# A change to a kernel

A Trainium2 kernel in Tile. Each change is traced through the code before it is run; then its result is given, and at the end why.

## The inputs

From the reference program:

~~~python
kernel_name = 'mk_gnn_ffn_d2_gnn_r8_5fb8da'
~~~

The reference program's inputs, by name, type and shape:

~~~text
x: float32 [6250, 256]
src: int32 [100000]
dst: int32 [100000]
L0_gnn_weight: float32 [256, 256]
L0_gnn_attn_l: float32 [4, 64]
L0_gnn_attn_r: float32 [4, 64]
L0_ffn_router_w1: float32 [256, 128]
L0_ffn_router_b1: float32 [128]
L0_ffn_router_w2: float32 [128, 6]
L0_ffn_router_b2: float32 [6]
L0_ffn_expert_w1: float32 [6, 256, 256]
L0_ffn_expert_b1: float32 [6, 256]
L0_ffn_expert_w2: float32 [6, 256, 256]
L0_ffn_expert_b2: float32 [6, 256]
L0_ffn_expert_w3: float32 [6, 256, 256]
L0_ffn_expert_b3: float32 [6, 256]
L1_gnn_W: float32 [256, 256]
L1_gnn_att_src: float32 [4, 64]
L1_gnn_att_dst: float32 [4, 64]
L1_gnn_bias: float32 [256]
L1_ffn_Wg: float32 [256, 8]
L1_ffn_bg: float32 [8]
L1_ffn_W1: float32 [8, 256, 1024]
L1_ffn_b1: float32 [8, 1024]
L1_ffn_W2: float32 [8, 1024, 256]
L1_ffn_b2: float32 [8, 256]
~~~

## The kernel

This version passes the check below. Parts that the changes do not touch are left out, as marked.

~~~python
from contextlib import ExitStack
from functools import partial
import concourse.bass as bass
import concourse.tile as tile
from concourse import mybir
from concourse._compat import with_exitstack
from concourse.masks import make_identity
F32 = mybir.dt.float32
BF16 = mybir.dt.bfloat16
I32 = mybir.dt.int32
AF = mybir.ActivationFunctionType
OP = mybir.AluOpType
# ... lines 13 to 26 left out
def gnn_moe_kernel(ctx: ExitStack, tc: tile.TileContext, a: dict, out: bass.AP):
# ... lines 28 to 30 left out
    NE = src.shape[0]
# ... lines 32 to 86 left out
    before = keep.tile([P, P], F32, name="before")
    nc.vector.tensor_scalar(before, iota_f, pos, None, op0=OP.is_gt)
    def order(ep, ps, wp):
# ... lines 90 to 98 left out
        nc.vector.scalar_tensor_tensor(lo, hi, -float(P), first, op0=OP.mult, op1=OP.add)
# ... lines 100 to 115 left out
        nc.vector.tensor_tensor_scan(run[:, 1:], hist, zero, 0.0, OP.add, OP.add)
# ... lines 117 to 123 left out
        nc.vector.tensor_scalar(at[:, 0, :NT], pc[:, :NT], -1.0, 0.0, op0=OP.add, op1=OP.max)
# ... lines 125 to 127 left out
        for g in range(0, NT, 7):
            wv = wp.tile([P, 7, P], F32, name=f"win{g}")
            wins.append((g, wv))
            for t in range(7):
                nc.gpsimd.indirect_dma_start(
                    out=wv[:, t, :], out_offset=None, in_=up_d[:, :],
                    in_offset=bass.IndirectOffsetOnAxis(ap=row_i[:, g + t : g + t + 1], axis=0),
                )
        yield "wait"
        for g, wv in wins:
            nc.vector.tensor_tensor(wv, wv, w_row[:, g : g + 7, None].to_broadcast([P, 7, P]), OP.is_lt)
            nc.vector.tensor_reduce(at[:, 1, g : g + 7], wv, AX.X, OP.add)
# ... lines 140 to 159 left out
        nc.vector.scalar_tensor_tensor(meta[:, :, 1], at[:, 0, :NT], float(P), at[:, 1, :NT], op0=OP.mult, op1=OP.add)
        nc.vector.scalar_tensor_tensor(meta[:, :, 2], dif[:, 0, :], float(P), dif[:, 1, :], op0=OP.mult, op1=OP.add)
        yield None
        kind = ep.tile([P, NT], F32, name="kind")
        nc.vector.tensor_scalar(kind, meta[:, :, 2], -1.0, float(TOP), op0=OP.mult, op1=OP.add)
# ... lines 165 to 188 left out
        nc.vector.tensor_tensor_scan(tot[:, 1, :], tot[:, 0, :], zero[:, :BINS], 0.0, OP.add, OP.add)
        nc.vector.tensor_sub(tot[:, 1, :], tot[:, 1, :], tot[:, 0, :])
        rank = ep.tile([P, NT], F32, name="rank_n")
        for g in range(0, NT, 7):
# ... lines 193 to 201 left out
            nc.vector.tensor_reduce(rank[:, g : g + 7], pl, AX.X, OP.add)
# ... lines 203 to 205 left out
        def put(t):
            i = nc.gpsimd.indirect_dma_start(
                out=meta_d[:, :], out_offset=bass.IndirectOffsetOnAxis(ap=rank_i[:, t : t + 1], axis=0),
                in_=meta[:, t, :], in_offset=None,
# ... lines 210 to 213 left out
    def sources(ep):
# ... lines 215 to 222 left out
        def take(t):
            nc.gpsimd.indirect_dma_start(
                out=idx[:, OFFS[t] : OFFS[t + 1]], out_offset=None, in_=flat,
                in_offset=bass.IndirectOffsetOnAxis(ap=start_i[:, t : t + 1], axis=0),
            )
        return [partial(take, t) for t in range(NT)]
    def room(ep, ps, bad):
# ... lines 230 to 242 left out
        nc.vector.tensor_reduce(fast, pb[:, :2], AX.X, OP.add)
        nc.vector.tensor_single_scalar(fast, fast, 0.0, op=OP.is_equal)
        ng = ep.tile([1, 1], F32, name="ng")
        nc.vector.tensor_scalar(ng, fast[0:1, :], -float(NT), float(NT), op0=OP.mult, op1=OP.add)
# ... lines 247 to 249 left out
    def edges(ep, self_):
        rows, rows_i = {}, {}
        full, part = NE // P, NE % P
        last = full // P
        rest = full - last * P
        for name, v, pad in (("dst", dst, -1), ("src", src, 0)):
# ... lines 256 to 263 left out
            if part:
                nc.sync.dma_start(
                    r[rest : rest + 1, last, :part],
# ... lines 267 to 313 left out
    def ranges(ep, ps, f):
# ... lines 315 to 321 left out
        nc.vector.tensor_scalar(down, up, -1.0, float(NCK * P + 1), op0=OP.mult, op1=OP.add)
# ... lines 323 to 337 left out
        nc.vector.tensor_scalar(ext[:, 1:2], ext[:, 1:2], -1.0, float(NCK * P), op0=OP.mult, op1=OP.add)
# ... lines 339 to 379 left out
    def gat_weight(pool, we, abs_):
        for j, ab in enumerate(abs_):
            pr_ = pool.tile([P, D], F32, name="att_pr", bufs=2)
            for k in range(2):
                nc.vector.tensor_mul(pr_, we[:, k, :D], ab)
                nc.vector.tensor_reduce(
                    we[:, k, D + j * H : D + (j + 1) * H],
                    pr_.rearrange("p (h c) -> p h c", h=H), AX.X, OP.add,
# ... lines 388 to 493 left out
    def takes0(pool, t0_d, a0_d, g, n):
        gt = pool.tile([P, n, D + H], F32, name="gt", bufs=3)
        al = pool.tile([P, n, H], F32, name="al", bufs=3)
        def take(out_t, tab, ids):
            nc.gpsimd.indirect_dma_start(out=out_t, out_offset=None, in_=tab[:, :],
                                         in_offset=bass.IndirectOffsetOnAxis(ap=ids, axis=0))
# ... lines 500 to 513 left out
    def mixed0(pool, q):
        g, n, s, m = q["g"], q["n"], q["s"], q["m"]
        nc.vector.tensor_reduce(m, s, AX.X, OP.add)
# ... lines 517 to 521 left out
        nc.vector.tensor_reduce(tmp, gv.rearrange("p t h c -> p t c h"), AX.X, OP.add)
# ... lines 523 to 541 left out
    class Routed:
        def __init__(self, name, n_e, keep_pool, ids, own=False, spare=None):
# ... lines 544 to 550 left out
            self.part = NT * P + self.n_blocks * NB
            self.parts = dram.tile([2 * self.part, D], F32, name=f"{name}_parts")
# ... lines 553 to 583 left out
            nc.vector.tensor_scalar(self.reg_b, reg, posb, float(self.null_row), op0=OP.add, op1=OP.subtract)
# ... lines 585 to 603 left out
        def choose(self, pool, g, n, rw, sc, pad):
# ... lines 605 to 610 left out
            for i in range(2):
# ... lines 612 to 617 left out
                if i == 0:
                    nc.vector.scalar_tensor_tensor(sc, hot, -BIG, sc, op0=OP.mult, op1=OP.add)
# ... lines 620 to 641 left out
        def place(self, pool, st):
# ... lines 643 to 656 left out
            nc.vector.tensor_reduce(slot_f, hots, AX.X, OP.add)
# ... lines 658 to 661 left out
        def scatters(self, n, rw, slot, pad):
            self.round += 1
            this = self.round
            def one(i, c):
                np_ = NTAIL if pad and i == n - 1 else P
                put = nc.gpsimd.indirect_dma_start(
                    out=self.table[:, :],
                    out_offset=bass.IndirectOffsetOnAxis(ap=slot[:np_, c, i : i + 1], axis=0),
                    in_=rw[:np_, i, :], in_offset=None,
# ... lines 671 to 686 left out
        def listed(self, pool, last):
# ... lines 688 to 697 left out
            nc.vector.tensor_copy(full, ci)
            more = pool.tile([P, n_e], F32, name="more")
            nc.vector.tensor_sub(more, full, self.full)
            end = pool.tile([P, n_e], F32, name="end_n", bufs=3)
            nc.vector.tensor_tensor_scan(end, more, self.zero, self.end[:, n_e - 1 : n_e], OP.add, OP.add)
            start = pool.tile([P, n_e], F32, name="start")
            nc.vector.tensor_sub(start, end, more)
            m = pool.tile([P, n_e], F32, name="hits")
            sel = pool.tile([P, 2, n_e], F32, name="sel")
            nc.vector.tensor_scalar(sel[:, 0, :], start, self.pos, None, op0=OP.is_gt)
            nc.vector.scalar_tensor_tensor(m, end, self.pos, sel[:, 0, :], op0=OP.is_gt, op1=OP.subtract)
            nc.vector.tensor_sub(start, self.full, start)
            nc.vector.scalar_tensor_tensor(start, start, float(NB), self.reg_b, op0=OP.mult, op1=OP.add)
            nc.vector.tensor_mul(sel[:, 1, :], start, m)
            nc.vector.tensor_mul(sel[:, 0, :], self.eid, m)
            got = pool.tile([P, 2], F32, name="got")
            nc.vector.tensor_reduce(got, sel, AX.X, OP.add)
            nc.vector.tensor_add(self.blk, self.blk, got)
            self.full, self.end = full, end
        def written(self, pool, psum):
            pm = psum.tile([P, 2, NB], F32, name="pT", bufs=1 if self.own else 2)
            pl = pm[0:1, :, :P]
            for i in range(2):
                nc.tensor.transpose(pl[:, i, :], self.blk[:, i : i + 1], ident)
            li = pool.tile([1, 2, P], I32, name="li", bufs=6)
            nc.vector.tensor_copy(li, pl)
            return li
        def expert(self, li, j):
            return nc.values_load(li[0:1, 0, j : j + 1], engines=[ET.SP], min_val=0, max_val=self.n_e - 1)
        def fetch(self, pool, li, j, out_bias, upto):
            e = self.expert(li, j)
            r = nc.values_load(li[0:1, 1, j : j + 1], engines=[ET.SP], min_val=0, max_val=self.null_row)
            xr = pool.tile([P, NTB, RW], F32, name="xr", bufs=4)
            rows = nc.sync.dma_start(xr, self.table[bass.ds(r, NB), :].rearrange("(t p) d -> p t d", p=P))
            self.apart(rows, *(f"puts{k}" for k in range(upto + 1, self.round + 1)))
            for k, writer in self.written_by:
                if k <= upto:
                    tc.add_manual_dep(rows.ins, writer.ins.name, mybir.DependencyInfo(
                        mybir.DependencyClass.Sync, mybir.DependencyReason.DATA), reason="the block's rows")
            tc.add_to_no_dep_group(f"{self.name}reads", rows.ins)
            bcol = pool.tile([P, self.n_c + 1], F32, name="bcol", bufs=4)
            nc.sync.dma_start(bcol, self.cols_d[bass.ds(e * P, P), :])
            ob = pool.tile([P, D], F32, name="ob", bufs=4)
            nc.sync.dma_start(ob, out_bias[bass.ds(e, 1), :].rearrange("e d -> (e d)").partition_broadcast(P))
            return e, xr, bcol, ob
        def turned(self, pool, psum, xn):
            pT = psum.tile([P, 2, NB], F32, name="pT", bufs=1 if self.own else 2)
            for i in range(NTB):
                for k in range(2):
                    nc.tensor.transpose(pT[:, k, i * P : (i + 1) * P], xn[:, i, k * P : (k + 1) * P], ident)
            xT = pool.tile([P, 2, NB], F32, name="bxT")
            nc.scalar.copy(xT, pT)
            return xT
        def places(self, pool, xr, bcol, j, tok=None):
            w = pool.tile([P, NTB], F32, name="bw", bufs=4)
            first = pool.tile([P, NTB], F32, name="bfirst", bufs=4)
            nc.vector.tensor_scalar(first, xr[:, :, C_E0], bcol[:, self.n_c : self.n_c + 1], None, op0=OP.is_equal)
            nc.vector.tensor_mul(w, xr[:, :, C_WD], first)
            nc.vector.tensor_add(w, w, xr[:, :, C_W1])
            if tok is None:
                tok = pool.tile([P, NTB], I32, name="btok", bufs=6)
            off = pool.tile([P, NTB], F32, name="boff", bufs=4)
            nc.vector.tensor_scalar(off, xr[:, :, C_TOK], float(NT * P), float(j * NB), op0=OP.is_ge, op1=OP.mult)
            nc.vector.tensor_add(off, off, xr[:, :, C_TOK])
            nc.vector.scalar_tensor_tensor(tok, first, float(self.part), off, op0=OP.mult, op1=OP.add)
            return w, tok, first
        def put(self, pool, b, i, py):
            y = self.drawn(pool, b, i, py)
            self.finish(b, i, y)
            return y, b["tok"][:, i : i + 1]
        def drawn(self, pool, b, i, py):
            y = pool.tile([P, D], F32, name="by", bufs=4 if self.own else 12)
            nc.scalar.activation(y, py, AF.Copy, scale=b["w"][:, i : i + 1])
            return y
        def finish(self, b, i, y):
            w = b["w"][:, i : i + 1]
            nc.vector.scalar_tensor_tensor(y, b["ob"], w, y, op0=OP.mult, op1=OP.add)
            if self.own:
                nc.vector.scalar_tensor_tensor(y, b["xr"][:, i, :D], b["first"][:, i : i + 1], y,
                                               op0=OP.mult, op1=OP.add)
# ... lines 778 to 784 stand in the diff
        def due(self, n_rows, last):
            open_rows = self.n_e * (NB - 1) if self.spare is None else self.spare
            return self.planned if last else max(0, -(-(2 * n_rows - open_rows) // NB))
        def compare(self, due, last):
            n = self.end[0:1, self.n_e - 1 : self.n_e]
            m = self.short[0:1, 1:2] if last else self.short[0:1, 0:1]
            if last:
                nc.vector.tensor_copy(m, n)
            else:
                nc.vector.scalar_tensor_tensor(m, n, float(due), m, op0=OP.is_lt, op1=OP.max)
        def left(self, out_i):
            s = self.short
            nc.vector.tensor_scalar(s[0:1, 0:1], s[0:1, 0:1], -float(self.planned), float(self.planned),
                                    op0=OP.mult, op1=OP.add)
            nc.vector.tensor_tensor(s[0:1, 1:2], s[0:1, 1:2], s[0:1, 0:1], OP.max)
            nc.vector.tensor_copy(out_i, s)
    def prepare0(fp, k):
        NX = a["L0_ffn_expert_w1"].shape[0]
        RH = a["L0_ffn_router_w1"].shape[1]
        k["rows"] = [bias_rows(fp, a["L0_ffn_expert_b1"], "b1"), bias_rows(fp, a["L0_ffn_expert_b2"], "b2"),
                     bias_rows(fp, a["L0_ffn_router_b1"].rearrange("(e h) -> e h", e=1), "rb1")]
        k["rw1"] = rw1 = fp.tile([P, 2, RH], F32, name="rw1")
        nc.scalar.dma_start(rw1, a["L0_ffn_router_w1"].rearrange("(k p) h -> p k h", p=P))
        k["rw2"] = rw2 = fp.tile([P, NX], F32, name="rw2")
        nc.scalar.dma_start(rw2, a["L0_ffn_router_w2"])
        k["rb2"] = rb2 = fp.tile([P, NX], F32, name="rb2")
        bcast_rows(rb2, a["L0_ffn_router_b2"])
        bcast_rows(bias_b, a["L1_gnn_bias"])
        k["we1"], ab1 = gat_load(k["g1w"], a["L1_gnn_W"], (a["L1_gnn_att_src"], a["L1_gnn_att_dst"]))
        yield None
        k["moe"] = moe = Routed("f0", NX, fp, w_row)
        yield None
        bc = fp.tile([P, NX, 4], F32, name="b12c")
        with tc.tile_pool(name="f0cp", bufs=1, space=PSUM) as psum:
            b1c, b2c, k["rb1"] = [bias_columns(fp, psum, r) for r in k["rows"]]
        nc.vector.tensor_copy(bc[:, :, 0:2], b1c.rearrange("p (e m) -> p e m", m=2))
        nc.vector.tensor_copy(bc[:, :, 2:4], b2c.rearrange("p (e m) -> p e m", m=2))
        moe.columns(bc.rearrange("p e m -> p (e m)"))
        yield None
        gat_weight(k["g1w"], k["we1"], ab1)
        yield None
    def ffn0(k0, t0_d, a0_d, late, order_pool):
        NX = a["L0_ffn_expert_w1"].shape[0]
        moe, rw1, rw2, rb1, rb2 = (k0[k] for k in ("moe", "rw1", "rw2", "rb1", "rb2"))
        with tc.tile_pool(name="f0g", bufs=1) as fp, tc.tile_pool(name="f0r", bufs=2) as rp, \
                tc.tile_pool(name="f0w", bufs=4) as wp, tc.tile_pool(name="f0h", bufs=2) as hp, \
                tc.tile_pool(name="g0b", bufs=2) as gp:
            with tc.tile_pool(name="f0p", bufs=2, space=PSUM) as psum:
                small = psum.tile([P, 512], F32, name="rt_small", bufs=1)
                def hidden(q):
                    n = q["n"] * P
                    ph = small[:, : 2 * P]
                    for k in range(2):
                        nc.tensor.matmul(ph[:, :n], rw1[:, k, :], q["xT"][:, k, :n], start=(k == 0), stop=(k == 1))
                    q["rh"] = rh = rp.tile([P, 2 * P], F32, name="rh")
                    nc.scalar.activation(rh[:, :n], ph[:, :n], AF.Relu, bias=rb1)
                def logits(q):
                    n = q["n"]
                    pl = small[:, 256 : 256 + n * NX]
                    for i in range(n):
                        nc.tensor.matmul(pl[:, i * NX : (i + 1) * NX], q["rh"][:, i * P : (i + 1) * P], rw2,
                                         start=True, stop=True)
                def scored(q):
                    n, sc = q["n"], q["sc"]
                    pl = small[:, 256 : 256 + n * NX]
                    nc.vector.tensor_add(sc, pl.rearrange("p (t e) -> p t e", e=NX),
                                         rb2[:, None, :].to_broadcast([P, n, NX]))
                    q["sm"] = m = rp.tile([P, n], F32, name="sm")
                    nc.vector.tensor_reduce(m, sc, AX.X, OP.max)
                    nc.vector.tensor_sub(sc, sc, m[:, :, None].to_broadcast([P, n, NX]))
                    nc.scalar.activation(sc, sc, AF.Exp)
                def softmax(q):
                    n, sc, m = q["n"], q["sc"], q["sm"]
                    nc.vector.tensor_reduce(m, sc, AX.X, OP.add)
                    nc.vector.reciprocal(m, m)
                    nc.vector.tensor_mul(sc, sc, m[:, :, None].to_broadcast([P, n, NX]))
                def normal(q):
                    g, n, rw, mv, rs = q["g"], q["n"], q["rw"], q["mv"], q["rs"]
                    sh = rp.tile([P, n], F32, name="shift")
                    nc.vector.reciprocal(rs, rs)
# ... lines 865 to 897 left out
                    py = psum.tile([P, NTB, D], F32, name="py", bufs=2)
# ... lines 899 to 1013 left out
    def gnn1(moe0, we, bias_b):
# ... lines 1015 to 1017 left out
        with tc.tile_pool(name="g1", bufs=2) as pool, tc.tile_pool(name="g1p", bufs=2, space=PSUM) as psum:
            loads = [(g, min(4, NT - g)) for g in range(0, NT, 4)]
            ys = {}
            def load():
# ... lines 1022 to 1024 left out
                for c in range(2):
                    y = pool.tile([P, 4, D], F32, name=f"yg{c}", bufs=4)
                    r = c * moe0.part + g * P
# ... lines 1028 to 1060 left out
    def gather(pool, tab, t, between):
# ... lines 1062 to 1065 left out
        nc.gpsimd.indirect_dma_start(
            out=own, out_offset=None, in_=tab[:, :],
            in_offset=bass.IndirectOffsetOnAxis(ap=node_i[:, t : t + 1], axis=0),
        )
        gs = []
        for c in range(n_c):
            k0, m = cuts[c], cuts[c + 1] - cuts[c]
            g = pool.tile([P, CH, D + H], F32, name="g", bufs=5)
            for k in range(m):
                o = OFFS[t] + k0 + k
                nc.gpsimd.indirect_dma_start(
                    out=g[:, k, :], out_offset=None, in_=halves(tab),
                    in_offset=bass.IndirectOffsetOnAxis(ap=idx[:, o : o + 1], axis=0),
# ... lines 1079 to 1098 left out
    def shares(pool, weights, q):
        K, lg = q["K"], q["lg"]
        den = pool.tile([P, H], F32, name="den")
        nc.vector.tensor_reduce(den, lg.rearrange("p k h -> p h k"), AX.X, OP.add)
# ... lines 1103 to 1122 left out
    def result(pool, sums, bias_b, q, x3):
        y = pool.tile([P, D], F32, name="att_y")
        nc.vector.tensor_add(y, sums[:, q["half"], :], bias_b)
        nc.vector.scalar_tensor_tensor(x3, y, 0.0, q["own"][:, D + 2 * H :], op0=OP.max, op1=OP.add)
    def general(tab, bias_b):
        W1 = D + H
        CX = D + 2 * H
        with tc.tile_pool(name="g1s", bufs=1) as sp, tc.tile_pool(name="g1k", bufs=1) as wk, \
# ... lines 1131 to 1136 left out
            with tc.For_i(0, n_g, 1) as w:
# ... lines 1138 to 1151 left out
                nc.vector.scalar_tensor_tensor(st_[:, CX:], st_[:, :D], 0.0, st_[:, CX:], op0=OP.max, op1=OP.add)
                nc.sync.dma_start(tab[bass.ds(w * P, P), CX:], st_[:, CX:])
    def process(wk, ps, tab, st_, den, wlo, wrow, t0):
# ... lines 1155 to 1164 left out
        for s in range(3):
            g = wk.tile([P, SB, W1], F32, name=f"g{s}")
            for j in range(SB):
                i = s * SB + j
                nc.gpsimd.indirect_dma_start(
                    out=g[:, j, :], out_offset=None, in_=halves(tab),
                    in_offset=bass.IndirectOffsetOnAxis(ap=sidx[:, i : i + 1], axis=0),
# ... lines 1172 to 1185 left out
        for s in range(3):
            for q in range(0, SB, 2):
# ... lines 1188 to 1193 left out
                for h in range(H):
                    junk = wk.tile([P, 2 * P], F32, name="junk")
                    nc.vector.tensor_tensor_reduce(
                        junk, mns[s][:, q * P : (q + 2) * P], pa[:, h, :], 1.0, cur[:, h : h + 1],
                        OP.add, OP.max, nxt[:, h : h + 1],
# ... lines 1199 to 1235 left out
    def ffn1(tab, bias_b):
# ... lines 1237 to 1287 left out
                        py = psum.tile([P, D], F32, name="py", bufs=2)
# ... lines 1289 to 1428 left out
        with tc.tile_pool(name="f1o", bufs=8) as op_, \
# ... lines 1430 to 1432 left out
            def load():
# ... lines 1434 to 1438 left out
                for c in range(2):
                    r = c * moe.part + g * P
# ... lines 1441 to 1458 left out
    def rest(moe, list_i, left_i):
        NX, _, HD = a["L1_ffn_W1"].shape
        NM = HD // P
        with tc.tile_pool(name="rs", bufs=1) as pool, tc.tile_pool(name="rsp", bufs=1, space=PSUM) as psum:
            first = nc.values_load(left_i[0:1, 0:1], min_val=0, max_val=moe.n_blocks)
            end = nc.values_load(left_i[0:1, 1:2], min_val=0, max_val=moe.n_blocks)
            with tc.For_i(first, end, 1) as j:
# ... lines 1466 to 1485 left out
                nc.vector.scalar_tensor_tensor(tok, first_, float(moe.part), xr[:, :, C_TOK],
                                               op0=OP.mult, op1=OP.add)
# ... lines 1488 to 1503 left out
                for i in range(NTB):
                    py = psum.tile([P, D], F32, name="py")
# ... lines 1506 to 1510 left out
                    nc.vector.scalar_tensor_tensor(y, ob, w[:, i : i + 1], y, op0=OP.mult, op1=OP.add)
                    nc.vector.scalar_tensor_tensor(y, xr[:, i, :D], first_[:, i : i + 1], y,
                                                   op0=OP.mult, op1=OP.add)
                    nc.gpsimd.indirect_dma_start(
                        out=moe.parts[:, :], out_offset=bass.IndirectOffsetOnAxis(ap=tok[:, i : i + 1], axis=0),
                        in_=y, in_offset=None)
# ... lines 1517 to 1555 left out
~~~

## The check

Each version is built for the chip and then run in the instruction-level simulator with its race detector on. The run must end, and the outputs must be finite and agree with the reference within bounds. A version can fail by a data race, a semaphore race, a deadlock, NaN or inf, wrong values, a read of memory that it has not written, or a refusal by the build. The simulator fills memory that was never written with NaN and refuses most reads of bytes that still belong to an earlier tile. Tile gives a tile its slot at its first write; tiles of one tag take their slots in the order in which the code first writes them, while other ready work may be reordered; a deadlock over slots is found when the kernel is built.

## Change 1, to the kernel above

~~~diff
--- before.py
+++ after.py
@@ -778,7 +778,7 @@
         def send(self, y, tok):
             put = nc.gpsimd.indirect_dma_start(
                 out=self.parts[:, :], out_offset=bass.IndirectOffsetOnAxis(ap=tok, axis=0),
-                in_=y, in_offset=None,
+                in_=y, in_offset=None, compute_op=OP.add,
             )
             self.apart(put, "parts")
             tc.add_to_no_dep_group(f"{self.name}parts", put.ins)
~~~

### Trace

1. One hunk, in `Routed.send`. The indirect scatter issued from GpSimd, with `out=self.parts[:, :]`, `ap=tok` and `in_=y`, gains `compute_op=OP.add`. It touches the DRAM tile `{name}_parts`, in layer 0 the SBUF tile `by` as source and the index column of `btok`, and the group `f"{self.name}parts"`. No shape, tag, slot count or PSUM bank changes.

2. Is the operand legal? Per-element accumulate is a feature of the software descriptor path, and the Trainium skill's DMA page ties it to GpSimd. The call is `nc.gpsimd.indirect_dma_start`. Both sides are F32: `parts` is `dram.tile([2 * self.part, D], F32)` and `by` is `[P, D], F32`, so nothing is cast. The same page treats an indirect scatter with accumulate-add as an existing form. No refusal follows.

3. What changes in the data flow? Before, row `tok[p]` of `parts` became `y[p]`. Now it becomes `parts[tok[p]] + y[p]`. The destination is therefore an input of every send, the first included.

4. Which rows does a send name? `places` forms `off = (C_TOK >= NT*P) * (j*NB) + C_TOK`, then `tok = first * part + off`. A real token with id below NT*P gives row id or part + id, depending on `first`, one row for each of its two choices. A padding row has C_TOK from NT*P up and is shifted by j*NB. For j=0 the shift is 0, for j=1 it is NB, and for the last planned block it is (n_blocks-1)*NB at most. `self.part = NT * P + self.n_blocks * NB` holds that range if a pad id lies in an NB-wide span, as this sizing indicates. The setting of C_TOK for pads is left out.

5. Are there repeated rows, either inside one DMA or between sends? By step 4, each choice of each token has its own row and each block has its own pad rows. With distinct rows, two accumulates in flight do not read or write each other's bytes, although `add_to_no_dep_group` leaves them without an edge. The body of `apart` is left out. The printed layout gives no overlap, so no lost addition and no race is established here.

6. Who wrote those rows before the first accumulate? `self.parts` is created by `dram.tile(...)`, and a tile call stores nothing. The printed writers are `send` itself and, in `rest`, a plain scatter into `moe.parts` for the leftover blocks. `rest` follows the planned blocks and serves other blocks, so it does not fill their rows first. No printed line stores zeros in `parts`. The remaining constructor lines, 553 to 583 and those after 584, are left out, so a fill there cannot be read off. The plain store needed none, because every row that is read back was fully overwritten.

7. By hand for layer 0, first block j=0, i=0: `finish` leaves a finite `y`. The send reads `parts[tok[p], 0:D]`, never written, hence NaN in the simulator. NaN + y is NaN and is stored. A middle block reads other rows, as untouched as the first, and gives NaN again. The last block does the same. Adding cannot clear it.

8. Does the result reach an output? `gnn1` loads with `r = c * moe0.part + g * P` into `yg{c}` for c = 0 and 1, which are exactly the token rows of both halves. Those values form the node features entering the second layer. The final phase likewise reads with `r = c * moe.part + g * P`. Both read the poisoned rows, so every token is affected.

9. Could this be caught as a forbidden read instead? The stated refusal concerns bytes that still belong to an earlier tile. `parts` is a DRAM tile under its own name, and no earlier owner of those bytes is printed. Never-written memory is filled with NaN, so the accumulate, if it proceeds, yields NaN. The out-of-bounds side is unchanged, since the indices are the same.

10. Does the add create a wait cycle? The same source and destination tiles are named, with the same group membership. An added read of `parts` inside the group faces only earlier sends. No new wait on a later instruction appears, so no deadlock follows.

11. Weighing: the NaN from an unfilled destination is certain on every schedule if no hidden fill exists, and it arises at the first send of layer 0. A race between accumulates is weaker because the rows are distinct. An uninitialised-read report is the nearest alternative label. The forecast is NaN on the way to the outputs.

Verdict before the run: it produces NaN or inf (chance of passing: 7 in 100).

### Result

The version produced NaN or inf.

~~~text
NonfiniteError: f0_parts_214 has 131072 nan elements, 100%
~~~

## Trying a fix

Steps 6 to 8 found this: `f0_parts_214` is layer 0's `parts`, added to without a fill. The 131072 elements match one `yg{c}` load, P*4*D with D likely 256. A repair must zero every row before any send; `Routed`'s constructor covers both layers.

~~~diff
--- before.py
+++ after.py
@@ -551,4 +551,9 @@
             self.part = NT * P + self.n_blocks * NB
             self.parts = dram.tile([2 * self.part, D], F32, name=f"{name}_parts")
+            with tc.tile_pool(name=f"{name}zp", bufs=1) as zp:
+                blank = zp.tile([P, 1, D], F32, name="blank")
+                nc.vector.memset(blank, 0.0)
+                nc.sync.dma_start(self.parts[:, :].rearrange("(t p) d -> p t d", p=P),
+                                  blank.to_broadcast([P, 2 * self.part // P, D]))
             self.table = dram.tile([n_e * REG + NB, RW], F32, name=f"{name}_rows")
             self.kp = kp = keep_pool
~~~

The fill covers all `2 * self.part` rows, a multiple of P, so each choice becomes 0 + y. It lies outside the group of the sends, so Tile should make them wait for it. The risks are an SBUF total raised by one short-lived tile of D floats per partition, a refused broadcast source, and an edge that the left-out body of `apart` may drop. The fill itself is likely sound. Chance of passing: 70 in 100.

The patched version passed the check.

The run confirms that zeroing `parts` in the constructor removes the NaN, and that the short-lived tile, the broadcast source and the order between fill and sends pass the check; the patched version was not run on a chip. The patch cures the fault and keeps the accumulate. It gives up a tile of D floats per partition for a time, and the sends now need the fill finished. The plain scatter in `rest` needs no fill. The text before the run asked for zeros in every row; the printed loads start at token rows, and no printed line reads the pad rows back, so the run does not show that the pad rows need them.

## Why change 1 failed

The Trainium skill's DMA page states the rule: an accumulating DMA reads its destination and writes it later, so the old bytes of every addressed row enter the sum. Before the change the plain store in `send` needed no fill, because it overwrote each row whatever the row held.

The same read-modify-write on a chip, which was not run, would add whatever the DRAM bytes held to each result, finite or not; the result would be right only where they held zero.

The trace in hindsight. The forecast was right. Step 6 decided it, by asking who writes `parts` before the first accumulate, and step 3 supplied the reason. Step 6 could not exclude a fill in the left-out constructor lines; the NaN result settles that none covered the rows reported, and the pass of the patched version bears out that a fill was what was missing. Step 4 left the range of the pad ids open, and step 5 left the body of `apart` unseen; the patched version passes with both as they were, but that does not show how the left-out lines work. The failing run stops at `f0_parts_214`, so the spread to the outputs in step 8 is not shown. Step 9's choice between NaN and a refused read is settled by the message. Step 6 is wrong that `rest` always serves other blocks: where `compare` has set the short flag to 1, `left` makes the first index 0, and `rest` starts again at block 0. This does not touch the cause, since `rest` loads the weights of layer 1 and the message names layer 0.

To carry over. When a DMA store gains an accumulate op, treat its destination as an input and find the line that initialises each addressed row whose sum is read later, before the first such DMA to that row.
